# A change to a kernel

A Trainium2 kernel in raw Bass. Each change is traced through the code before it is run; then its result is given, and at the end why.

## The inputs

From the reference program:

~~~python
kernel_name = 'mk_adaln_attn_ffn_d1_seqx_r8_28af5c'
~~~

The reference program's inputs, by name, type and shape:

~~~text
x: float32 [16, 128, 128]
cond_1024: float32 [16, 128]
L0_cond_gate_w: float32 [384, 4]
L0_cond_gate_b: float32 [4]
L0_cond_time_w: float32 [128, 8]
L0_cond_time_b: float32 [8]
L0_cond_ew1: float32 [4, 128, 512]
L0_cond_eb1: float32 [4, 512]
L0_cond_ew2: float32 [4, 512, 128]
L0_cond_eb2: float32 [4, 128]
L0_cond_sw1: float32 [128, 512]
L0_cond_sb1: float32 [512]
L0_cond_sw2: float32 [512, 128]
L0_cond_sb2: float32 [128]
L0_attn_in_proj_w: float32 [772, 128]
L0_attn_conv_w: float32 [512, 4]
L0_attn_conv_b: float32 [512]
L0_attn_dt_bias: float32 [4]
L0_attn_A_log: float32 [4]
L0_attn_D: float32 [4]
L0_attn_norm_w: float32 [256]
L0_attn_out_proj_w: float32 [128, 256]
L0_cond2_weight_matrix: float32 [256, 128]
L0_cond2_W_proj: float32 [128, 128]
L0_cond2_b_proj: float32 [128]
L0_ffn_w1: float32 [512, 128]
L0_ffn_b1: float32 [512]
L0_ffn_w2: float32 [128, 512]
L0_ffn_b2: float32 [128]
~~~

## The kernel

This version passes the check below. Parts that the changes do not touch are left out, as marked.

~~~python
import concourse.bass as bass
from concourse import mybir
from contextlib import ExitStack
import math
class Order:
    def __init__(self, eng, sem):
        self.eng, self.sem, self.count = eng, sem, 0
    def step(self, ins):
        self.count += 1
        ins.then_inc(self.sem, 1)
        return self.count
    def wait(self, mark=None):
        self.eng.wait_ge(self.sem, self.count if mark is None else mark)
    def link(self, ins):
        self.step(ins)
        self.wait()
def build(nc, x, cond, gate_w, gate_b, time_w, time_b, ew1, eb1, ew2, eb2, sw1, sb1, sw2, sb2,
# ... lines 18 to 24 left out
    AX = mybir.AxisListType
    P = 128
    B, L, DM = x.shape
# ... lines 28 to 30 left out
    DI = out_w.shape[1]
    JI = DI // P
    NH = dt_bias.shape[0]
    HD = DI // NH
    CD = conv_w.shape[0]
    JC = CD // P
    KW = conv_w.shape[1]
    F = f_w1.shape[0]
    FC = F // P
    GB = 4
    NG = B // GB
    GT = GB * L
    GP = GB // 2
    L3 = L // 3
    EPS = 1e-5
# ... lines 46 to 48 left out
    GR = GB * NH
    XS, WS, CS, IS = 8.0, 1024.0, 8.0, 64.0
    XC = JI
    ctx = ExitStack()
    with ctx:
        def sb(name, shape, dt=f32):
            return ctx.enter_context(nc.sbuf_tensor(name, shape, dt))
        def sem(name):
            return ctx.enter_context(nc.semaphore(name))
        bank = [ctx.enter_context(nc.psum_tensor(f"bank{i}", [P, 512], f32)) for i in range(8)]
# ... lines 59 to 154 left out
        dt_all = sb("dt_all", [P, B, NH])
        dA_all = sb("dA_all", [P, GR])
# ... lines 157 to 162 left out
        x_dt = sb("x_dt", [P, GB, DI])
# ... lines 164 to 166 left out
        y_ms = sb("y_ms", [P, GB])
# ... lines 168 to 180 left out
        wmean = sb("wmean", [P, 2])
        wscale = sb("wscale", [P, 2])
        ssq = sb("ssq", [P, 2, 2, GB])
        amax = sb("amax", [P, 2, 2, GB])
        ms = sb("ms", [P, 2, 2, GB])
        rr = sb("rr", [P, 2, 2, GB])
        cl = sb("cl", [P, 2, 2, GB])
        inv = sb("inv", [P, 2, 2, GB])
# ... lines 189 to 195 stand in the diff
        q1 = sb("q1", [P, GT], bf16)
        q1_T = sb("q1_T", [P, GT], bf16)
        h_sq = sb("h_sq", [P, F])
        q2 = sb("q2", [P, GB, F], bf16)
        q2_T = sb("q2_T", [P, GB, F], bf16)
        y_out = sb("y_out", [P, GB, DM])
        names = """proj_in shared_in experts_in down_s_in downs_in bias_in in_in ffn_in gate_in mix_in rows_in
            dA_out dA_in out_sent v_order p_order ident_ready idle_ready consts
# ... lines 204 to 207 left out
            c_T_psum c_hi_ready c_lo_ready dt_psum dt_in dt_exp dt_w dt_ln dt_mul dA_ready dA_T_psum dA_row_ready dA_psum D_diag_ready
            in_psum in_hi_ready in_ready in_tap_ready out_ready
# ... lines 210 to 217 stand in the diff
        ROWS = 5
        LAST = NG - 1
        def col(c, n=1):
            return cols[:, c:c + n]
        IN_PARTS = ((slice(0, X0), bank[7][:, 0:X0]), (slice(X0, TAP0), bank[6][:, DI:2 * DI]),
                    (slice(TAP0, TAP0 + 2 * BC), bank[4][:, :]), (slice(TAP0 + 2 * BC, TAP0 + 4 * BC), bank[5][:, :]))
        def grp(t, g):
            return t[:, g * GB:(g + 1) * GB, :].rearrange("p b d -> p (b d)")
        def ffn_bank(g, b):
# ... lines 227 to 232 stand in the diff
            return bank[c % 2] if g else bank[(0, 1, 2, 0)[c]]
        def done(g, p=None):
            return g + 1 if p is None else LAST + 1 + p
        def batches(p=None):
            return range(GB) if p is None else range(2 * p, 2 * p + 2)
        def span(p=None):
            return slice(0, GB) if p is None else slice(2 * p, 2 * p + 2)
        def over(p=None, n=DM):
            return slice(0, GB * n) if p is None else slice(2 * p * n, (2 * p + 2) * n)
# ... lines 242 to 245 left out
        def _(sp):
# ... lines 247 to 256 left out
            for lo in (0, 32, 64):
                for dst, src in ((b2_rows[lo:lo + E, :], eb2),
                                 (b2_rows[lo + E:lo + E + 1, :], sb2.rearrange("(c p) -> c p", p=P))):
                    sp.dma_start(dst, src).then_inc(s["bias_in"], 16)
            for dst, src in ((in_nat[:, :, :], in_w[0:6 * P, :].rearrange("(c p) d -> p c d", p=P)),
# ... lines 262 to 267 left out
                sp.dma_start(dst, src).then_inc(s["in_in"], 16)
            for dst, src in ((w1_nat[:, :, :], f_w1.rearrange("(c p) d -> p c d", p=P)), (w2_nat[:, :], f_w2),
                             (b1_sb[:, :], f_b1.partition_broadcast(P)), (b2_sb[:, :], f_b2.partition_broadcast(P))):
                sp.dma_start(dst, src).then_inc(s["ffn_in"], 16)
            sp.dma_start(proj_sb[:, :], proj_w).then_inc(s["proj_in"], 16)
            def spread_decays(g):
# ... lines 274 to 276 left out
                if g:
                    sp.wait_ge(s["scan_done"], g * GB)
                sp.dma_start(dA_bc[:, :, :].rearrange("p b n -> p (b n)"),
                             dA_dram[g, :].partition_broadcast(P)).then_inc(s["dA_in"], 16)
            def send(g, p=None):
# ... lines 282 to 288 stand in the diff
                    send(g - 2)
            send(LAST - 2)
            send(LAST - 1)
            for p in range(GP):
                send(LAST, p)
            sp.wait_ge(s["out_sent"], 16 * (LAST + GP))
        @block.gpsimd
        def _(pool):
# ... lines 297 to 312 left out
            order.wait()
# ... lines 314 to 321 left out
            order.wait()
# ... lines 323 to 325 left out
            order.wait()
            pool.sem_inc(s["consts"], 1)
            order.step(pool.tensor_copy(identb[:, :], ident[:, :]))
            order.wait()
# ... lines 330 to 333 left out
            order.wait()
# ... lines 335 to 342 left out
            def residual(g):
                pool.wait_ge(s["y_added"], (g + 1) * GB)
                pool.wait_ge(s["dA_ready"], g + 1)
# ... lines 346 to 359 left out
            def times_D(g):
                pool.wait_ge(s["x_ready"], (g + 1) * XC)
                if g:
                    pool.wait_ge(s["y_g_ready"], g * GP)
# ... lines 364 to 368 left out
            def norm_power(g, p=None):
                pool.wait_ge(s["ms_ready"], done(g, p))
                pool.tensor_tensor(y_r[:, span(p)], y_ms[:, span(p)], minus_half[:, span(p)], ALU.pow)\
                    .then_inc(s["yr_ready"], 1)
            def add_b2(g):
                pool.wait_ge(s["r_grp_ready"], (g + 1) * GB)
                pool.tensor_tensor(res[:, g * GB:(g + 1) * GB, :], r_grp[:, :, :],
                                   b2_sb[:, :].unsqueeze(1).broadcast_to([P, GB, DM]), ALU.add)\
                    .then_inc(s["res_b2_ready"], 1)
            def quant_power(g, k, p=None):
                pool.wait_ge(s[f"ssq{k + 1}"], g * GB + batches(p).stop)
                order.link(pool.tensor_scalar(ms[:, g % 2, k, span(p)], ssq[:, g % 2, k, span(p)], EPS * (DM, F)[k], None,
# ... lines 381 to 386 stand in the diff
            order.link(pool.tensor_copy(b2_first[64:NR, :], b2_rows[64:NR, :]))
            order.link(pool.tensor_tensor(b2_parts[64:NR, :], b2_rows[64:NR, :], b2_first[64:NR, :], ALU.subtract))
# ... lines 389 to 392 left out
            for k in range(KW):
# ... lines 394 to 411 left out
            f, m = LAST - 1, LAST
            norm_power(m, 0)
# ... lines 414 to 419 stand in the diff
            quant_power(m, 1, 1)
        @block.scalar
        def _(act):
# ... lines 423 to 425 left out
            for src, c in small:
                act.dma_start(rows[c:c + src.shape[0], :], src).then_inc(s["rows_in"], 16)
            assert len(small) == ROWS
            for dst, src in ((time_w_sb[:, :], time_w),
# ... lines 430 to 432 left out
                act.dma_start(dst, src).then_inc(s["gate_in"], 16)
# ... lines 434 to 456 left out
            def shared_gelu(g, c):
# ... lines 458 to 460 left out
                act.activation(hid_s[:, g % 2, c, :], shared_bank(g, c)[:, :], ACT.Gelu_apprx_tanh, bias=col(C_SB1 + c),
                               scale=1.0 / (XS * WS)).then_inc(s["gelu_s_done"], 1)
            def slot_gelu(g, u):
# ... lines 464 to 467 left out
                for c in range(HC):
                    at = slice(c * L, (c + 1) * L)
                    ins = act.activation(hid[:, u % 4, at], bank[u % 2][:, at], ACT.Gelu_apprx_tanh,
                                         bias=slot_bias[:, b, k, c:c + 1], scale=1.0 / (XS * WS))
                ins.then_inc(s["gelu_done"], 1)
            def copy_shared(g):
                act.wait_ge(s["down_s_done"], g + 1)
                if g:
                    act.wait_ge(s["c_T_psum"], g * GP)
                    act.wait_ge(s["res_ready"], g)
                act.copy(c_grp[:, :, :].rearrange("p b d -> p (b d)"), bank[3][:, :]).then_inc(s["y_s_copied"], 1)
            def first_parts(g, p):
                act.wait_ge(s["c_T_psum"], g * GP + p + 1)
                act.activation(c_hi[:, g * GT + 2 * p * L:g * GT + (2 * p + 2) * L], bank[2 + p][:, 0:2 * L], ACT.Copy,
                               scale=CS).then_inc(s["c_hi_ready"], 1)
            def in_first(n):
                at, src = IN_PARTS[n]
                act.wait_ge(s["in_psum"], n + 1)
                act.activation(in_hi[:, at], src, ACT.Copy, scale=IS).then_inc(s["in_hi_ready"], 1)
# ... lines 487 to 505 left out
            def decay_exp(g):
                act.wait_ge(s["dt_mul"], g + 1)
                act.activation(dA_all[:, :], dt_t[0][:, :], ACT.Exp, scale=-1.0).then_inc(s["dt_exp"], 1)
            def last_tap(g, j):
                act.wait_ge(s["xr_psum"], g * XC + j + 1)
                if g:
                    act.wait_ge(s["xs_T_psum"], g * GP)
# ... lines 513 to 515 left out
            def silu_x(g, j):
                act.wait_ge(s["x_conv_ready"], g * XC + j + 1)
                act.activation(xbc[:, j, :], xbc[:, j, :], ACT.Silu, bias=col(C_CB + j),
                               scale=1.0 / (CS * IS)).then_inc(s["x_ready"], 1)
            def silu_bc(g, n):
# ... lines 521 to 523 left out
                act.activation(xbc[:, JI + n, :], bank[n][:, :], ACT.Silu, bias=col(C_CB + JI + n),
                               scale=1.0 / (CS * IS)).then_inc(s["bc_ready"], 1)
            def silu_z(g, j):
                act.wait_ge(s["z_psum"], g * JI + j + 1)
                if g:
                    act.wait_ge(s["y_g_ready"], g * GP)
                act.activation(z_act[:, j, :], bank[j][:, :], ACT.Silu, scale=1.0 / (CS * IS)).then_inc(s["z_ready"], 1)
# ... lines 531 to 535 left out
            def squares(g, p):
                act.wait_ge(s["y_g_ready"], g * GP + p + 1)
                if g:
                    act.wait_ge(s["ss_psum"], g)
                act.activation(y_sq[:, :, pair_cols(p)], y_g[:, :, pair_cols(p)], ACT.Square).then_inc(s["y_sq_ready"], 1)
            def copy_r_T(g, p=None):
                act.wait_ge(s["rT_psum"], done(g, p))
                if g:
                    act.wait_ge(s["e_psum"], g)
                src = bank[5][:, :] if p is None else bank[2 + p][:, 0:2 * L]
                act.copy(r_T[:, over(p, L)], src).then_inc(s["rT_ready"], 1)
            def copy_e(g, p=None):
                act.wait_ge(s["e_psum"], done(g, p))
                if g:
                    act.wait_ge(s["q1_ready"], g)
                src = bank[4][:, :] if p is None else bank[4 + p][:, 0:2 * DM]
                act.copy(e_grp[:, span(p), :].rearrange("p b d -> p (b d)"), src).then_inc(s["e_ready"], 1)
            def squares_1(g, p=None):
                act.wait_ge(s["e_ready"], done(g, p))
                for b in batches(p):
                    act.activation(e_sq[:, b * DM:(b + 1) * DM], e_grp[:, b, :], ACT.Square,
                                   accum_out=ssq[:, g % 2, 0, b:b + 1])\
                        .then_inc(s["ssq1"], 1)
            def copy_q1_T(g, p=None):
                act.wait_ge(s["q1T_psum"], done(g, p))
                if g:
                    act.wait_ge(s["h_psum"], g * GB)
                if p is None:
                    act.copy(q1_T[:, :], bank[7][:, 0:GT // 2].bitcast(bf16)).then_inc(s["q1T_ready"], 1)
                else:
                    act.activation(q1_T[:, over(p, L)], bank[p][:, 0:2 * L], ACT.Copy, bias=-MAGIC)\
                        .then_inc(s["q1T_ready"], 1)
            def gelu(g, b):
                act.wait_ge(s["h_pre_ready"], g * GB + b + 1)
                act.activation(h_of(g)[:, b, :], h_of(g)[:, b, :], ACT.Gelu).then_inc(s["h_act_ready"], 1)
            def squares_2(g, b):
                act.wait_ge(s["h_act_ready"], g * GB + b + 1)
                if g + b:
                    act.wait_ge(s["ssq2"], g * GB + b)
                act.activation(h_sq[:, :], h_of(g)[:, b, :], ACT.Square,
                               accum_out=ssq[:, g % 2, 1, b:b + 1]).then_inc(s["ssq2"], 1)
            def copy_q2_T(g, b):
                act.wait_ge(s["q2T_psum"], g * GB + b + 1)
# ... lines 579 to 584 stand in the diff
            for c in range(HC):
                shared_gelu(0, c)
# ... lines 587 to 607 left out
            for g in range(NG):
# ... lines 609 to 648 left out
                copy_r_T(g)
# ... lines 650 to 655 left out
                first_parts(e, 1)
                if e < LAST:
# ... lines 658 to 676 stand in the diff
            squares_2(f, 2)
            copy_q1_T(m, 1)
            squares_2(f, 3)
            for p in range(GP):
                for b in batches(p):
                    gelu(m, b)
                for b in batches(p):
# ... lines 684 to 690 stand in the diff
            order = Order(dve, s["v_order"])
            v, link = nc.vector, order.link
# ... lines 693 to 715 left out
            v.memset(q2_T[:, 0, :], 0.0).then_inc(s["idle_ready"], 1)
# ... lines 717 to 724 left out
            order.wait()
# ... lines 726 to 739 left out
            v.tensor_reduce(gmax[:, :], gl[:, :], AX.X, ALU.max, negate=True).then_inc(s["gl_ready"], 1)
# ... lines 741 to 759 left out
            order.wait()
# ... lines 761 to 784 left out
            order.wait()
# ... lines 786 to 790 left out
            order.wait()
# ... lines 792 to 799 left out
            def add_slots(g, p):
                dve.wait_ge(s["y_s_copied"], g + 1)
                dve.wait_ge(s["down_done"], g * U + 4 * p + 4)
                order.wait(w_slot_at)
                at = bank[2 + p][:, :].rearrange("q (b k d) -> q b k d", k=K, d=DM)
                first = []
                for k in range(K):
                    for b in range(2):
                        if k:
                            order.wait(first[b])
# ... lines 810 to 816 left out
            def second_parts(g, p):
                dve.wait_ge(s["c_hi_ready"], g * GP + p + 1)
# ... lines 819 to 822 left out
            def in_second(n):
                at, src = IN_PARTS[n]
# ... lines 825 to 827 left out
            def out_weights():
# ... lines 829 to 831 left out
                for h in range(NH):
                    lo = h % 2 * HD
                    order.step(v.tensor_copy(D_col[lo:lo + HD, h // 2:h // 2 + 1], D_all[lo:lo + HD, h:h + 1]))
                order.wait()
                dve.sem_inc(s["out_ready"], 1)
            def weight_means():
# ... lines 838 to 844 stand in the diff
                link(v.tensor_copy(uw[:, :], bank[6][0:B, 0:P]))
                exact_parts(uw[:, :], uw_rest, uw_parts, B)
                for k in range(3):
                    order.step(v.tensor_copy(uw_rows[32 * k:32 * k + B, :], uw_parts[:, k, :]))
                order.wait()
                dve.sem_inc(s["uw_ready"], 1)
            def steps(g):
                return dt_all[:, g * GB:(g + 1) * GB, :].rearrange("p b h -> p (b h)")
# ... lines 853 to 863 left out
            def step_sums(g):
                dve.wait_ge(s["dt_exp"], 2 * g + 2)
                v.tensor_scalar(dt_t[2][:, :], dt_t[1][:, :], 1.0, None, ALU.add).then_inc(s["dt_w"], 1)
# ... lines 867 to 869 left out
            def step_decays(g):
# ... lines 871 to 874 left out
                v.tensor_tensor(dt_t[0][:, :].rearrange("p (b h) -> p b h", h=NH), dt_all[:, g * GB:(g + 1) * GB, :],
                                A_pos[:, :].unsqueeze(1).broadcast_to([P, GB, NH]), ALU.mult).then_inc(s["dt_mul"], 1)
            def decay_starts(g):
                dve.wait_ge(s["dt_exp"], 2 * g + 3)
                v.memset(dA_all[0:1, :], 0.0).then_inc(s["dA_ready"], 1)
# ... lines 880 to 884 left out
            def conv_x(g, k):
                back = KW - 1 - k
                for j in range(XC):
                    if k == KW - 2:
                        dve.wait_ge(s["x_tap_ready"], g * XC + j + 1)
                    else:
                        order.wait(tap_at[j])
                    acc = xbc[:, j, :].rearrange("p (b t) -> p b t", t=L)[:, :, back:]
                    raw = bank[4 + j][:, :].rearrange("p (b t) -> p b t", t=L)[:, :, 0:L - back]
                    ins = v.scalar_tensor_tensor(out=acc, in0=raw, scalar=conv_w_sb[:, j, k:k + 1], in1=acc,
                                                 op0=ALU.mult, op1=ALU.add)
                    if k:
                        tap_at[j] = order.step(ins)
                    else:
                        ins.then_inc(s["x_conv_ready"], 1)
            tap_at = {}
            def x_times_dt(g, p):
                dve.wait_ge(s["xs_T_psum"], g * GP + p + 1)
                if g:
                    dve.wait_ge(s["y_psum"], g * GB)
                dtb = dt_all[:, g * GB + 2 * p:g * GB + 2 * p + 2, :].rearrange("p b h -> p (b h)")
                v.tensor_tensor(x_dt[:, 2 * p:2 * p + 2, :].rearrange("p b (h q) -> p (b h) q", q=HD),
                                bank[5 - p][:, :].rearrange("p (m q) -> p m q", q=HD),
                                dtb.unsqueeze(2).broadcast_to([P, 2 * NH, HD]),
                                ALU.mult).then_inc(s["x_dt_ready"], 1)
            def scan(g, b):
                if b == 0:
                    dve.wait_ge(s["consts"], 2)
                    if g:
# ... lines 914 to 920 stand in the diff
                v.tensor_tensor_scan(out=mixer[:, b, :], data0=decays,
                                     data1=ident4[:, :, :].rearrange("p h t -> p (h t)"), initial=0.0,
                                     op0=ALU.mult, op1=ALU.add).then_inc(s["scan_done"], 1)
            def mix(g, b):
                dve.wait_ge(s["scan_done"], g * GB + b + 1)
                dve.wait_ge(s["g_copied"], g + 1)
                v.tensor_tensor(mixer[:, b, :].rearrange("p (h t) -> p h t", t=L),
                                mixer[:, b, :].rearrange("p (h t) -> p h t", t=L),
                                g_sb[:, b * L:(b + 1) * L].unsqueeze(1).broadcast_to([P, NH, L]),
                                ALU.mult).then_inc(s["mix_ready"], 1)
            def gate_y(g, p):
                dve.wait_ge(s["z_ready"], (g + 1) * JI)
                dve.wait_ge(s["y_psum"], g * GB + 2 * p + 2)
                if g:
                    dve.wait_ge(s["out_proj_psum"], g)
                    dve.wait_ge(s["y_sq_ready"], g * GP)
                at = pair_cols(p)
                y = bank[4 + p][:, :].rearrange("q (j n) -> q j n", j=JI)
                if g < LAST:
                    dve.wait_ge(s["xD_ready"], g + 1)
                    link(v.tensor_tensor(y_g[:, :, at], y, xD[:, :, at], ALU.add))
                    y = y_g[:, :, at]
                v.tensor_tensor(y_g[:, :, at], y, z_act[:, :, at], ALU.mult).then_inc(s["y_g_ready"], 1)
            def sum_halves(g, p):
# ... lines 945 to 954 stand in the diff
                dve.wait_ge(s["res_ready"], g + 1)
                if g:
                    dve.wait_ge(s["rT_psum"], g)
                    dve.wait_ge(s["res_b2_ready"], g)
                for b in batches(p):
                    src = bank[4][:, b * DM:(b + 1) * DM] if p is None else bank[p][:, b % 2 * DM:(b % 2 + 1) * DM]
# ... lines 961 to 974 stand in the diff
                at = span(p)
                dve.wait_ge(s[f"rr{k + 1}"], done(g, p))
                order.wait(inv_at[g, k, p])
# ... lines 978 to 990 stand in the diff
                    ins = v.tensor_scalar(q1_f[:, b * DM:(b + 1) * DM], e_grp[:, b, :],
                                          qm[:, g % 2, 0, b:b + 1], MAGIC, ALU.mult, ALU.add)
                    if not as_f32(g, 0):
                        order.step(ins)
                if not as_f32(g, 0):
                    order.wait()
                    if g:
                        dve.wait_ge(s["q1T_psum"], g)
                    ins = v.tensor_scalar(q1[:, over(p)], q1_f[:, over(p)], MAGIC, None, ALU.subtract)
# ... lines 1000 to 1014 stand in the diff
                    .then_inc(s["q2_f_ready"], 1)
            def whole_2(g, b):
                dve.wait_ge(s["q2_f_ready"], g * GB + b + 1)
                if g:
                    dve.wait_ge(s["q2T_psum"], g * GB)
                v.tensor_scalar(q2[:, b, :], h_of(g)[:, b, :], MAGIC, None, ALU.subtract).then_inc(s["q2_ready"], 1)
            def copy_q2_T(g, b):
                dve.wait_ge(s["q2T_psum"], g * GB + b + 1)
                if g:
# ... lines 1024 to 1040 stand in the diff
            in_second(0)
            in_second(1)
            out_weights()
# ... lines 1044 to 1050 left out
            for g in range(NG):
# ... lines 1052 to 1054 left out
                    scales_in(f, 0)
                step_sums(g)
                step_decays(g)
# ... lines 1058 to 1065 stand in the diff
                decay_rows(g)
                conv_x(g, 1)
                conv_x(g, 0)
                if f >= 0:
                    for b in range(GB):
                        scale_h(f, b)
                scan(g, 0)
                scan(g, 1)
                x_times_dt(g, 0)
# ... lines 1075 to 1101 left out
                mean_square(g)
                if f >= 0:
                    round_2(f, 2)
                    round_2(f, 3)
                    whole_2(f, 2)
# ... lines 1107 to 1113 stand in the diff
                if f >= 0:
                    copy_q2_T(f, 2)
                    copy_q2_T(f, 3)
                largest_1(g)
                inverses(g, 0)
                add_slots(e, 1)
                second_parts(e, 1)
# ... lines 1121 to 1165 stand in the diff
            for p in range(GP):
# ... lines 1167 to 1182 stand in the diff
        def _(pe):
            mm, tr = pe.matmul, pe.transpose
            def keep_busy(n, w, moving):
                for _ in range(n):
                    mm(bank[0][:, :], w, moving, start=True, stop=True)
            idle = q2_T[:, 0, 0:P], q2_T[:, 0, :]
# ... lines 1189 to 1288 left out
            def project_dt(g):
                pe.wait_ge(s["in_ready"], 1)
                pe.wait_ge(s["c_lo_ready"], g * GP + 2)
                w = slice(DI, DI + NH)
                for b in range(GB):
                    at = slice(g * GT + b * L, g * GT + (b + 1) * L)
# ... lines 1295 to 1307 stand in the diff
                pe.wait_ge(s["dA_ready"], g + 1)
                tr(bank[3][0:GR, 128:128 + L], dA_all[:, :], ident[:, :]).then_inc(s["dA_T_psum"], 1)
            def x_proj(g, j):
                if g:
                    pe.wait_ge(s["rT_ready"], g)
                    pe.wait_ge(s["e_ready"], g)
                pe.wait_ge(s["in_ready"], len(IN_PARTS))
                w, at = slice(X0 + j * P, X0 + (j + 1) * P), slice(g * GT, (g + 1) * GT)
                three(bank[4 + j][:, :], in_hi[:, w], in_lo[:, w], c_hi[:, at], c_lo[:, at]).then_inc(s["xr_psum"], 1)
            def conv_proj(g, n, taps):
                if taps[0] == 0:
                    if g < LAST:
                        pe.wait_ge(s["gelu_s_done"], (g + 1) * HC + 3 + n)
                    else:
                        pe.wait_ge(s["gelu_done"], g * U + U - 1 + n)
                dst = bank[n][:, :].rearrange("p (b t) -> p b t", t=L)
                hi = c_hi[:, g * GT:(g + 1) * GT].rearrange("p (b t) -> p b t", t=L)
                lo = c_lo[:, g * GT:(g + 1) * GT].rearrange("p (b t) -> p b t", t=L)
                for k in taps:
                    w0 = TAP0 + (KW - 1 - k) * BC + n * P
                    w = slice(w0, w0 + P)
                    to, of = slice(k, L), slice(0, L - k)
                    mm(dst[:, :, to], in_hi[:, w], hi[:, :, of], start=(k == 0), stop=False)
                    mm(dst[:, :, to], in_hi[:, w], lo[:, :, of], start=False, stop=False)
                    ins = mm(dst[:, :, to], in_lo[:, w], hi[:, :, of], start=False, stop=(k == KW - 1))
                if taps[-1] == KW - 1:
                    ins.then_inc(s["bc_psum"], 1)
# ... lines 1335 to 1338 left out
            def transpose_x(g, p):
                pe.wait_ge(s["x_ready"], (g + 1) * XC)
                for b in range(2):
                    for j in range(JI):
                        ins = tr(bank[5 - p][:, (b * JI + j) * P:(b * JI + j + 1) * P],
                                 xbc[:, j, (2 * p + b) * L:(2 * p + b + 1) * L], ident[:, :])
                ins.then_inc(s["xs_T_psum"], 1)
            def c_dot_b(g):
# ... lines 1347 to 1349 left out
                else:
                    pe.wait_ge(s["c_lo_ready"], g * GP + 1)
# ... lines 1352 to 1355 left out
            def heads(g, b):
                p = b // 2
                pe.wait_ge(s["x_dt_ready"], g * GP + 2)
                if g == LAST and b % 2 == 0:
                    pe.wait_ge(s["D_diag_ready"], JI)
                    for j in range(JI):
                        mm(bank[4 + p][:, j * 2 * L:(j + 1) * 2 * L], D_diag[:, j, :], xbc[:, j, pair_cols(p)],
                           start=(j == 0), stop=False)
                pe.wait_ge(s["mix_ready"], g * GB + b + 1)
                for h in range(NH):
                    lo = h % 2 * HD
                    at = (h // 2 * 2 + b % 2) * L
                    ins = mm(bank[4 + p][lo:lo + HD, at:at + L], x_dt[:, b, h * HD:(h + 1) * HD],
                             mixer[:, b, h * L:(h + 1) * L], start=(g < LAST),
                             stop=(g < LAST or b % 2 == 1 and h >= NH - 2))
                ins.then_inc(s["y_psum"], 1)
            def out_proj(g, p):
                pe.wait_ge(s["y_g_ready"], g * GP + p + 1)
# ... lines 1374 to 1381 left out
            def sum_squares(g, p=None):
                if p is None:
                    pe.wait_ge(s["y_g_ready"], (g + 1) * GP)
                    pe.wait_ge(s["y_sum_ready"], (g + 1) * GP)
# ... lines 1386 to 1388 left out
                else:
                    pe.wait_ge(s["y_sq_ready"], g * GP + p + 1)
# ... lines 1391 to 1394 left out
                ins.then_inc(s["ss_psum"], 1)
            def transpose_r(g, p=None):
                pe.wait_ge(s["r_grp_ready"], g * GB + batches(p).stop)
                if p is None:
                    pe.wait_ge(s["ms_ready"], g + 1)
# ... lines 1400 to 1402 left out
                ins.then_inc(s["rT_psum"], 1)
            def mix_condition(g, p=None):
# ... lines 1405 to 1407 left out
                else:
                    pe.wait_ge(s["y_g_ready"], g * GP + p + 1)
# ... lines 1410 to 1415 left out
            def mix_product(g, p=None):
                to = bank[4][:, :] if p is None else bank[4 + p][:, 0:2 * P]
                pe.wait_ge(s["rT_ready"], done(g, p))
# ... lines 1419 to 1421 left out
                ins.then_inc(s["e_psum"], 1)
            def transpose_q1(g, p=None):
                pe.wait_ge(s["q1_ready"], done(g, p))
                if p is not None:
                    pe.wait_ge(s["r_grp_ready"], g * GB + batches(p).stop)
                elif g:
                    pe.wait_ge(s["y_out_ready"], g)
# ... lines 1429 to 1436 left out
                ins.then_inc(s["q1T_psum"], 1)
            def ffn_up(g, b):
                pe.wait_ge(s["q1T_ready"], done(g, b // 2 if g == LAST else None))
                if g == LAST:
                    pe.wait_ge(s["e_ready"], done(g, b // 2))
                else:
                    if b >= 2:
# ... lines 1444 to 1449 stand in the diff
                pe.wait_ge(s["q2_f_ready" if as_f32(g, 1) else "q2_ready"], g * GB + b + 1)
                if g == LAST or b < 2:
                    pe.wait_ge(s["h_pre_ready"], (g + 1) * GB)
                else:
                    pe.wait_ge(s["q2T_ready"], g * GB + b - 1)
                for c in range(FC):
                    if as_f32(g, 1):
                        ins = tr(ffn_bank(g, b)[:, c * L:(c + 1) * L], h_of(g)[:, b, c * P:(c + 1) * P], ident[:, :])
                    else:
                        ins = tr(ffn_bank(g, b)[:, c * L // 2:(c + 1) * L // 2].bitcast(bf16),
                                 q2[:, b, c * P:(c + 1) * P], identb[:, :])
                ins.then_inc(s["q2T_psum"], 1)
# ... lines 1462 to 1474 stand in the diff
            pe.wait_ge(s["up_lo_ready"], 1)
            for c in range(3):
                shared_up(0, c)
            pe.wait_ge(s["spread_ready"], 1)
            mm(bank[3][:, 0:B * (K * E + K)], ones[0:B, :], spread[:, :, :].rearrange("k b e -> k (b e)"),
# ... lines 1480 to 1504 left out
            tr(bank[7][:, DI:DI + NH], in_nat_dt[:, :], ident[0:NH, 0:NH]).then_inc(s["in_psum"], 1)
# ... lines 1506 to 1528 left out
            mm(bank[7][:, 0:2], ones[:, :], wsum[:, :], start=True, stop=True).then_inc(s["sum_psum"], 1)
# ... lines 1530 to 1541 left out
            for g in range(NG):
# ... lines 1543 to 1554 left out
                else:
                    pe.wait_ge(s["out_ready"], 1)
                    pe.wait_ge(s["proj_in"], 16)
                    mm(bank[6][:, 0:B], proj_sb[:, :], col(C_COND, B), start=True, stop=True).then_inc(s["u_psum"], 1)
# ... lines 1559 to 1575 left out
                if f < 0:
                    pe.wait_ge(s["u_ready"], 1)
                    pe.wait_ge(s["mix_in"], 16)
                    mm(bank[6][0:B, 0:P], u_T[:, :], mix_sb[:, 0, :], start=True, stop=True).then_inc(s["uw_psum"], 1)
# ... lines 1580 to 1601 left out
                else:
                    pe.wait_ge(s["uw_ready"], 1)
                    for k, q in enumerate((w1_q, w2_q)):
                        pe.wait_ge(s["w_q_ready"], k + 1)
                        for c in range(FC):
                            src = q[:, c, :] if k == 0 else q[:, c * P:(c + 1) * P]
# ... lines 1608 to 1625 left out
                    shared_up(e + 1, 2)
                transpose_c(e, 1)
# ... lines 1628 to 1653 stand in the diff
                transpose_r(m, p)
            for p in range(GP):
                mix_product(m, p)
            keep_busy(6, identb[:, :], w1_qT[:, :])
            for p in range(GP):
                transpose_q1(m, p)
                for b in batches(p):
                    ffn_up(m, b)
# ... lines 1662 to 1690 left out
~~~

## The check

Each version is built for the chip and then run in the instruction-level simulator with its race detector on. The run must end, and the outputs must be finite and agree with the reference within bounds. A version can fail by a data race, a semaphore race, a deadlock, NaN or inf, wrong values, a read of memory that it has not written, or a refusal by the build. The simulator fills memory that was never written with NaN and refuses most reads of bytes that still belong to an earlier tile.

## Change 1, to the kernel above

~~~diff
--- before.py
+++ after.py
@@ -189,7 +189,7 @@
         qm = sb("qm", [P, 2, 2, GB])
         qs = sb("qs", [P, 2, 2, GB])
         qk = sb("qk", [P, 2, 2, GB])
-        wmean_127 = sb("wmean_127", [P, 2])
+        wmean_root = sb("wmean_root", [P, 2])
         e_grp = sb("e_grp", [P, GB, DM])
         e_sq = sb("e_sq", [P, GT])
         q1_f = sb("q1_f", [P, GT])
@@ -210,8 +210,8 @@
             abs_done sum_psum wmean_ready w_q_ready w_qT_psum w_qT_ready
             xr_psum x_tap_ready x_conv_ready x_ready bc_psum bc_ready z_psum z_ready xD_ready xs_T_psum x_dt_ready g_psum g_copied scan_done mix_ready
             y_psum y_g_ready y_sq_ready y_sum_ready ss_psum ms_ready yr_ready out_proj_psum r_grp_ready res_b2_ready
-            rT_psum rT_ready e_psum e_ready ssq1 rr1 q1_ready q1T_psum q1T_ready h_psum h_pre_ready h_act_ready
-            ssq2 rr2 q2_f_ready q2_ready q2T_psum q2T_ready o_psum y_out_ready""".split()
+            rT_psum rT_ready e_psum e_ready ssq1 amax1 rr1 qk1 q1_ready q1T_psum q1T_ready h_psum h_pre_ready h_act_ready
+            ssq2 amax2 rr2 qk2 q2_f_ready q2_ready q2T_psum q2T_ready q2T_last_ready o_psum y_out_ready""".split()
         s = {n: sem(n) for n in names}
         x_in = [sem(f"x_in{g}") for g in range(NG)]
         X_BANK = (7, 4, 5, 6)
@@ -227,6 +227,10 @@
             return bank[(2, 4, 3, 5)[b]] if g == LAST else bank[6 + b % 2]
         def h_of(g):
             return dA_bc if g == LAST else h_buf
+        def out_of(g):
+            return e_sq[:, :].rearrange("p (b d) -> p b d", d=DM) if g == LAST else y_out
+        def decay_bank(b):
+            return bank[(3, 2, 6, 3)[b]]
         def as_f32(g, k):
             return g >= LAST - k
         def shared_bank(g, c):
@@ -282,7 +286,7 @@
                 sp.wait_ge(s["y_out_ready"], done(g, p))
                 at = batches(p)
                 sp.dma_start(out[g * GB + at.start:g * GB + at.stop, :, :].rearrange("b t d -> t b d"),
-                             y_out[:, span(p), :]).then_inc(s["out_sent"], 16)
+                             out_of(g)[:, span(p), :]).then_inc(s["out_sent"], 16)
             for g in range(LAST):
                 spread_decays(g)
                 if g >= 2:
@@ -381,6 +385,12 @@
                                               ALU.add))
                 pool.tensor_tensor(rr[:, g % 2, k, span(p)], ms[:, g % 2, k, span(p)], minus_half[:, span(p)], ALU.pow)\
                     .then_inc(s[f"rr{k + 1}"], 1)
+                pool.wait_ge(s[f"rr{k + 1}"], done(g, p) if k == 0 or g == LAST else g + 1)
+                pool.wait_ge(s[f"amax{k + 1}"], done(g, p) if k == 0 else g * GB + batches(p).stop)
+                order.link(pool.tensor_tensor(qs[:, g % 2, k, span(p)], amax[:, g % 2, k, span(p)], rr[:, g % 2, k, span(p)],
+                                              ALU.mult))
+                pool.tensor_scalar(qk[:, g % 2, k, span(p)], qs[:, g % 2, k, span(p)], 1e-5 / math.sqrt((DM, F)[k]),
+                                   wmean_root[:, k:k + 1], ALU.max, ALU.mult).then_inc(s[f"qk{k + 1}"], 1)
             pool.wait_ge(s["bias_in"], 16 * 7)
             for lo in (0, 32):
                 order.link(pool.tensor_copy(b2_parts[lo:lo + E + 1, :], b2_rows[lo:lo + E + 1, :]))
@@ -414,6 +424,7 @@
             norm_power(m, 1)
             quant_power(m, 0, 0)
             quant_power(m, 0, 1)
+            pool.wait_ge(s["h_psum"], m * GB + 1)
             add_b2(m)
             quant_power(f, 1)
             quant_power(m, 1, 0)
@@ -579,6 +590,19 @@
                 if g:
                     act.wait_ge(s["o_psum"], g)
                 act.activation(q2_T[:, b, :], ffn_bank(g, b)[:, :], ACT.Copy, bias=-MAGIC).then_inc(s["q2T_ready"], 1)
+            def mean_square(g, p):
+                act.wait_ge(s["ss_psum"], done(g, p))
+                act.activation(y_ms[:, span(p)], bank[p][:, 2 * DM:2 * DM + 2], ACT.Copy, scale=1.0 / DI, bias=EPS)\
+                    .then_inc(s["ms_ready"], 1)
+            def x_times_dt(g, p):
+                act.wait_ge(s["xs_T_psum"], g * GP + p + 1)
+                act.wait_ge(s["y_psum"], g * GB)
+                for b in batches(p):
+                    for h in range(NH):
+                        at = slice(b % 2 * DI + h * HD, b % 2 * DI + (h + 1) * HD)
+                        ins = act.activation(x_dt[:, b, h * HD:(h + 1) * HD], bank[5 - p][:, at], ACT.Copy,
+                                             scale=dt_all[:, g * GB + b, h:h + 1])
+                ins.then_inc(s["x_dt_ready"], 1)
             def condition():
                 act.wait_ge(s["u_psum"], 1)
                 act.activation(u_T[:, :], bank[6][:, 0:B], ACT.Gelu, bias=col(C_PB)).then_inc(s["u_ready"], 1)
@@ -658,19 +682,23 @@
                     shared_gelu(e + 1, 2)
                     shared_gelu(e + 1, 3)
             f, m = LAST - 1, LAST
+            x_times_dt(m, 0)
+            x_times_dt(m, 1)
             act.preload_act_table_set("gelu_and_others")
+            gelu(f, 0)
+            gelu(f, 1)
             squares(m, 0)
             squares(m, 1)
-            gelu(f, 0)
-            gelu(f, 1)
+            mean_square(m, 0)
+            gelu(f, 2)
+            mean_square(m, 1)
+            gelu(f, 3)
             copy_r_T(m, 0)
-            copy_r_T(m, 1)
             copy_e(m, 0)
             squares_1(m, 0)
+            copy_r_T(m, 1)
             copy_e(m, 1)
             squares_1(m, 1)
-            gelu(f, 2)
-            gelu(f, 3)
             squares_2(f, 0)
             squares_2(f, 1)
             copy_q1_T(m, 0)
@@ -684,7 +712,7 @@
                     squares_2(m, b)
             for b in range(GB):
                 copy_q2_T(f, b)
-            for b in batches(1):
+            for b in range(3):
                 copy_q2_T(m, b)
         @block.vector
         def _(dve):
@@ -838,7 +866,8 @@
                 dve.wait_ge(s["sum_psum"], 1)
                 link(v.tensor_scalar(wmean[:, :], bank[7][:, 0:2], 1.0 / (F * DM), 1e-5, ALU.mult, ALU.max))
                 link(v.reciprocal(wscale[:, :], wmean[:, :]))
-                link(v.tensor_scalar(wmean_127[:, :], wmean[:, :], 1.0 / 127.0, None, ALU.mult))
+                for k in range(2):
+                    link(v.tensor_scalar(wmean_root[:, k:k + 1], wmean[:, k:k + 1], math.sqrt((DM, F)[k]) / 127.0, None, ALU.mult))
                 dve.sem_inc(s["wmean_ready"], 1)
             def condition_parts():
                 dve.wait_ge(s["uw_psum"], 1)
@@ -914,7 +943,7 @@
                         dve.wait_ge(s["y_psum"], g * GB)
                 if g == LAST:
                     dve.wait_ge(s["dA_psum"], b + 1)
-                    decays = bank[3 - b % 2][:, :]
+                    decays = decay_bank(b)[:, :]
                 else:
                     dve.wait_ge(s["dA_in"], 16 * (g + 1))
                     decays = dA_bc[:, b, :]
@@ -945,10 +974,9 @@
                 dve.wait_ge(s["y_sq_ready"], g * GP + p + 1)
                 at = pair_cols(p)
                 v.tensor_tensor(y_sq[:, 0, at], y_sq[:, 0, at], y_sq[:, 1, at], ALU.add).then_inc(s["y_sum_ready"], 1)
-            def mean_square(g, p=None):
-                dve.wait_ge(s["ss_psum"], done(g, p))
-                src = bank[5][:, 0:GB] if p is None else bank[p][:, 2 * DM:2 * DM + 2]
-                v.tensor_scalar(y_ms[:, span(p)], src, 1.0 / DI, EPS, ALU.mult, ALU.add).then_inc(s["ms_ready"], 1)
+            def mean_square(g):
+                dve.wait_ge(s["ss_psum"], g + 1)
+                v.tensor_scalar(y_ms[:, :], bank[5][:, 0:GB], 1.0 / DI, EPS, ALU.mult, ALU.add).then_inc(s["ms_ready"], 1)
             def add_residual(g, p=None):
                 dve.wait_ge(s["out_proj_psum"], done(g, p))
                 dve.wait_ge(s["yr_ready"], done(g, p))
@@ -961,14 +989,14 @@
                     v.scalar_tensor_tensor(out=r_grp[:, b, :], in0=src,
                                            scalar=y_r[:, b:b + 1], in1=res[:, g * GB + b, :],
                                            op0=ALU.mult, op1=ALU.add).then_inc(s["r_grp_ready"], 1)
-            amax_at, inv_at, qm_at = {}, {}, {}
+            inv_at, qm_at = {}, {}
             def largest_1(g, p=None):
                 dve.wait_ge(s["e_ready"], done(g, p))
-                amax_at[g, 0, p] = order.step(v.tensor_reduce(amax[:, g % 2, 0, span(p)], e_grp[:, span(p), :], AX.X,
-                                                              ALU.max, apply_absolute_value=True))
+                v.tensor_reduce(amax[:, g % 2, 0, span(p)], e_grp[:, span(p), :], AX.X, ALU.max, apply_absolute_value=True)\
+                    .then_inc(s["amax1"], 1)
             def inverses(g, k, p=None):
                 at = span(p)
-                order.wait(amax_at[g, k, p])
+                dve.wait_ge(s[f"amax{k + 1}"], done(g, p) if k == 0 else g * GB + batches(p).stop)
                 link(v.tensor_scalar(cl[:, g % 2, k, at], amax[:, g % 2, k, at], 1.0 / 127.0, 1e-32, ALU.mult, ALU.max))
                 inv_at[g, k, p] = order.step(v.reciprocal(inv[:, g % 2, k, at], cl[:, g % 2, k, at]))
             def scales_in(g, k, p=None):
@@ -978,13 +1006,6 @@
                 qm_at[g, k, p] = order.step(v.scalar_tensor_tensor(
                     out=qm[:, g % 2, k, at], in0=rr[:, g % 2, k, at], scalar=127.0 / 1e-5 * math.sqrt((DM, F)[k]),
                     in1=inv[:, g % 2, k, at], op0=ALU.mult, op1=ALU.min))
-            def scales_out(g, k, p=None):
-                at = span(p)
-                link(v.scalar_tensor_tensor(out=qs[:, g % 2, k, at], in0=amax[:, g % 2, k, at],
-                                            scalar=math.sqrt((DM, F)[k]), in1=rr[:, g % 2, k, at],
-                                            op0=ALU.mult, op1=ALU.mult))
-                link(v.tensor_scalar(qk[:, g % 2, k, at], qs[:, g % 2, k, at], 1e-5, wmean_127[:, k:k + 1],
-                                     ALU.max, ALU.mult))
             def round_1(g, p=None):
                 order.wait(qm_at[g, 0, p])
                 for b in batches(p):
@@ -1000,15 +1021,15 @@
                 ins.then_inc(s["q1_ready"], 1)
             def scale_h(g, b):
                 dve.wait_ge(s["h_psum"], g * GB + b + 1)
+                dve.wait_ge(s["qk1"], done(g, b // 2 if g == LAST else None))
                 if 0 < g < LAST:
                     dve.wait_ge(s["q2_ready"], g * GB)
                 v.scalar_tensor_tensor(out=h_of(g)[:, b, :], in0=ffn_bank(g, b)[:, :], scalar=qk[:, g % 2, 0, b:b + 1],
                                        in1=b1_sb[:, :], op0=ALU.mult, op1=ALU.add).then_inc(s["h_pre_ready"], 1)
             def largest_2(g, b):
                 dve.wait_ge(s["h_act_ready"], g * GB + b + 1)
-                mark = order.step(v.tensor_reduce(amax[:, g % 2, 1, b:b + 1], h_of(g)[:, b, :], AX.X, ALU.max,
-                                                  apply_absolute_value=True))
-                amax_at[g, 1, None] = amax_at[g, 1, b // 2] = mark
+                v.tensor_reduce(amax[:, g % 2, 1, b:b + 1], h_of(g)[:, b, :], AX.X, ALU.max, apply_absolute_value=True)\
+                    .then_inc(s["amax2"], 1)
             def round_2(g, b, p=None):
                 order.wait(qm_at[g, 1, p])
                 v.tensor_scalar(h_of(g)[:, b, :], h_of(g)[:, b, :], qm[:, g % 2, 1, b:b + 1], MAGIC, ALU.mult, ALU.add)\
@@ -1024,17 +1045,18 @@
                     dve.wait_ge(s["o_psum"], g)
                 if as_f32(g, 1):
                     v.tensor_scalar(q2_T[:, b, :], ffn_bank(g, b)[:, :], MAGIC, None, ALU.subtract)\
-                        .then_inc(s["q2T_ready"], 1)
+                        .then_inc(s["q2T_last_ready"], 1)
                 else:
                     v.tensor_copy(q2_T[:, b, :], ffn_bank(g, b)[:, 0:F // 2].bitcast(bf16)).then_inc(s["q2T_ready"], 1)
             def output(g, p=None):
                 dve.wait_ge(s["o_psum"], done(g, p))
+                dve.wait_ge(s["qk2"], done(g, p))
                 dve.wait_ge(s["res_b2_ready"], g + 1)
-                if g:
+                if 0 < g < LAST:
                     dve.wait_ge(s["out_sent"], g * 16)
                 for b in batches(p):
                     at = slice(b * DM, (b + 1) * DM) if p is None else slice(b % 2 * DM, (b % 2 + 1) * DM)
-                    ins = v.scalar_tensor_tensor(out=y_out[:, b, :], in0=bank[7 if p is None else 6 + p][:, at],
+                    ins = v.scalar_tensor_tensor(out=out_of(g)[:, b, :], in0=bank[7 if p is None else p][:, at],
                                                  scalar=qk[:, g % 2, 1, b:b + 1], in1=res[:, g * GB + b, :],
                                                  op0=ALU.mult, op1=ALU.add)
                 ins.then_inc(s["y_out_ready"], 1)
@@ -1058,8 +1080,6 @@
                 if f >= 0:
                     round_1(f)
                 decay_starts(g)
-                if f >= 0:
-                    scales_out(f, 0)
                 conv_x(g, 2)
                 if g == LAST:
                     break
@@ -1107,7 +1127,6 @@
                     whole_2(f, 3)
                 add_residual(g)
                 if f >= 0:
-                    scales_out(f, 1)
                     copy_q2_T(f, 0)
                     copy_q2_T(f, 1)
                 second_parts(e, 0)
@@ -1121,45 +1140,41 @@
                 if f >= 0:
                     output(f)
             f, m = LAST - 1, LAST
+            conv_x(m, 1)
+            conv_x(m, 0)
             scan(m, 0)
             scan(m, 1)
-            conv_x(m, 1)
-            conv_x(m, 0)
             scan(m, 2)
+            mix(m, 0)
+            mix(m, 1)
             scan(m, 3)
-            x_times_dt(m, 0)
-            x_times_dt(m, 1)
-            for b in range(GB):
-                mix(m, b)
+            mix(m, 2)
+            mix(m, 3)
+            scale_h(f, 0)
+            scale_h(f, 1)
             gate_y(m, 0)
             gate_y(m, 1)
-            scale_h(f, 0)
-            mean_square(m, 0)
-            scale_h(f, 1)
-            mean_square(m, 1)
+            scale_h(f, 2)
+            scale_h(f, 3)
             add_residual(m, 0)
             add_residual(m, 1)
-            scale_h(f, 2)
-            scale_h(f, 3)
+            largest_2(f, 0)
             largest_1(m, 0)
             inverses(m, 0, 0)
             largest_1(m, 1)
             inverses(m, 0, 1)
-            largest_2(f, 0)
             scales_in(m, 0, 0)
             round_1(m, 0)
             scales_in(m, 0, 1)
             round_1(m, 1)
-            scales_out(m, 0, 0)
-            scales_out(m, 0, 1)
             largest_2(f, 1)
+            largest_2(f, 2)
             scale_h(m, 0)
             scale_h(m, 1)
-            largest_2(f, 2)
+            largest_2(f, 3)
+            inverses(f, 1)
             scale_h(m, 2)
             scale_h(m, 3)
-            largest_2(f, 3)
-            inverses(f, 1)
             scales_in(f, 1)
             for b in range(GB):
                 round_2(f, b)
@@ -1167,16 +1182,11 @@
                 for b in batches(p):
                     largest_2(m, b)
                 inverses(m, 1, p)
-            scales_out(f, 1)
-            for p in range(GP):
                 scales_in(m, 1, p)
                 for b in batches(p):
                     round_2(m, b, p)
-            scales_out(m, 1, 0)
-            for b in batches(0):
-                copy_q2_T(m, b)
             output(f)
-            scales_out(m, 1, 1)
+            copy_q2_T(m, 3)
             output(m, 0)
             output(m, 1)
         @block.tensor
@@ -1295,13 +1305,14 @@
                     ins = three(bank[3][:, b * NH:(b + 1) * NH], c_hi[:, at], c_lo[:, at], in_hi[:, w], in_lo[:, w])
                 ins.then_inc(s["dt_psum"], 1)
             def broadcast_dA(b):
-                if b < 2:
-                    pe.wait_ge(s["dA_ready"], LAST + 1)
-                else:
-                    pe.wait_ge(s["scan_done"], LAST * GB + b - 1)
+                pe.wait_ge(s["dA_ready"], LAST + 1)
+                if b == 2:
+                    pe.wait_ge(s["q2T_ready"], (LAST - 1) * GB)
+                if b == 3:
+                    pe.wait_ge(s["scan_done"], LAST * GB + 1)
                 for h in range(NH):
                     r = b * NH + h
-                    ins = mm(bank[3 - b % 2][:, h * L:(h + 1) * L], dA_all[:, r:r + 1].broadcast_to([P, P]),
+                    ins = mm(decay_bank(b)[:, h * L:(h + 1) * L], dA_all[:, r:r + 1].broadcast_to([P, P]),
                              ident[:, :], start=True, stop=True)
                 ins.then_inc(s["dA_psum"], 1)
             def transpose_dA(g):
@@ -1444,6 +1455,8 @@
                         pe.wait_ge(s["h_pre_ready"], g * GB + b - 1)
                     elif g:
                         pe.wait_ge(s["q2T_ready"], g * GB)
+                if g == LAST - 1 and b == 0:
+                    pe.wait_ge(s["scan_done"], LAST * GB + 3)
                 mm(ffn_bank(g, b)[:, :], q1_T[:, b * L:(b + 1) * L], w1_qT[:, :], start=True, stop=True)\
                     .then_inc(s["h_psum"], 1)
             def transpose_q2(g, b):
@@ -1462,13 +1475,13 @@
             def ffn_down(g, p=None):
                 if p is None:
                     pe.wait_ge(s["q2T_ready"], (g + 1) * GB)
-                else:
-                    pe.wait_ge(s["y_out_ready"], g)
                 for n, b in enumerate(batches(p)):
-                    if p is not None:
+                    if p is not None and b == GB - 1:
+                        pe.wait_ge(s["q2T_last_ready"], 1)
+                    elif p is not None:
                         pe.wait_ge(s["q2T_ready"], g * GB + b + 1)
                     for c in range(FC):
-                        ins = mm(bank[7 if p is None else 6 + p][:, n * DM:(n + 1) * DM], q2_T[:, b, c * L:(c + 1) * L],
+                        ins = mm(bank[7 if p is None else p][:, n * DM:(n + 1) * DM], q2_T[:, b, c * L:(c + 1) * L],
                                  w2_qT[:, c, :], start=(c == 0), stop=(c == FC - 1))
                 ins.then_inc(s["o_psum"], 1)
             pe.wait_ge(s["x_lo_ready"], 1)
@@ -1628,26 +1641,28 @@
                 if e < LAST:
                     shared_up(e + 1, 3)
             f, m = LAST - 1, LAST
+            conv_proj(m, 1, range(KW))
             broadcast_dA(0)
             broadcast_dA(1)
-            conv_proj(m, 1, range(KW))
+            broadcast_dA(2)
             transpose_q1(f)
             z_proj(m, 0)
             z_proj(m, 1)
-            broadcast_dA(2)
+            broadcast_dA(3)
             c_dot_b(m)
-            broadcast_dA(3)
+            transpose_x(m, 0)
+            transpose_x(m, 1)
             ffn_up(f, 0)
             ffn_up(f, 1)
-            transpose_x(m, 0)
-            transpose_x(m, 1)
-            for b in range(GB):
-                heads(m, b)
+            heads(m, 0)
+            heads(m, 1)
+            heads(m, 2)
+            heads(m, 3)
+            ffn_up(f, 2)
+            ffn_up(f, 3)
             for p in range(GP):
                 out_proj(m, p)
                 sum_squares(m, p)
-            ffn_up(f, 2)
-            ffn_up(f, 3)
             for p in range(GP):
                 mix_condition(m, p)
             for p in range(GP):
~~~

### Trace

1. Hunks in order.
- `wmean_127` becomes `wmean_root`.
- Semaphores `amax1/2`, `qk1/2` and `q2T_last_ready` are added.
- `out_of(LAST)` is `e_sq`; `decay_bank` is (3,2,6,3); `send` reads `out_of`.
- Pool `quant_power` now also makes `qs` and `qk`; a wait on `h_psum` precedes `add_b2(m)`.
- ScalarE gains `mean_square` and `x_times_dt` for m, gets a new tail order, and runs `copy_q2_T(m, 0..2)`.
- VectorE: `scales_out` is gone, `largest_*` increment semaphores, `scale_h` and `output` wait on `qk`, the tail is reordered, and `output(m,p)` reads bank p.
- TensorE: `broadcast_dA` waits change, `ffn_up(f,0)` gets a `scan_done` wait, `ffn_down(m,p)` goes to bank p, and the tail is reordered.

2. Arithmetic of `qk`. Old: max(amax·√D·rr, 1e-5)·wmean/127. New: max(amax·rr, 1e-5/√D)·(wmean·√D/127). These are equal. `wmean_root` columns 0 and 1 are both written by the `for k in range(2)` loop, each through `link`. Does Pool read them too early? `quant_power` waits for `amax1`, first raised by VectorE `largest_1(0)`. If `weight_means` is called before the loop, as its place among the setup helpers suggests, its links have already drained; the call line is left out.

3. Slot reuse, parity g%2. Pool writes `qk[g%2,0]` after `amax1 >= g+1`. VectorE `scale_h(g-2)` sits in iteration g-1, ahead of `largest_1(g)`, and the Trainium skill gives VectorE a strict FIFO. Reverse direction: `largest_1(g)` overwrites the amax that Pool read for g-2, but `scale_h(g-2)` waited for `qk1 >= g-1`. For k=1, `output(g-2)` waits for `qk2 >= g-1` and runs in iteration g-1, before `largest_2(g,·)`. Group m-2 is output inside the loop and f-1 likewise, so both parities close.

4. Counts. `amax1`: LAST increments, then LAST+1 and LAST+2 from the halves, equal to `done(m,p)`. `amax2`: four per group; `inverses(m,1,0)` asks m·4+2, issued after `largest_2(m,1)`. `rr2` for f asks g+1 = LAST, for m LAST+1 and LAST+2. `qk1`/`qk2` rise once per call in the same order. Pool waits on its own `rr` before multiplying, which closes the read-after-write.

5. `x_times_dt` on ScalarE. It reads banks 5 and 4 after `xs_T_psum`, and writes `x_dt` after `y_psum >= m*GB`, when heads(f) are finished. The scale operand `dt_all[..., h:h+1]` is [P,1] fp32, a form the activation accepts; the bias is immediate. Are the `dt_all` bytes written? `decay_exp(m)` waited for `dt_mul`, whose instruction reads `dt_all` on VectorE. Its call is among unseen ScalarE lines, but VectorE `decay_starts(m)` needs `dt_exp >= 2g+3`, and x_conv, x_ready and `xs_T_psum` follow it. That closes the order without the unseen call. `heads` waits for `x_dt_ready >= m*GP+2`, so both halves are read before the D_diag matmuls overwrite banks 4 and 5.

6. `mean_square` on ScalarE reads two columns of bank p after `ss_psum >= done(m,p)`. VectorE reads bank p only after `yr_ready`, which follows `ms_ready`; TensorE is by then in bank 1 or elsewhere. No two engines share bank p at once. `y_ms` was last read by Pool for f, ordered through yr, r_grp, rT_psum and ScalarE's `copy_r_T(f)`.

7. Decay banks. broadcast 0 goes to bank 3, 1 to bank 2, 2 to bank 6, 3 to bank 3. Bank 3 reuse waits for `scan_done >= LAST*4+1`, scan 0. Bank 6 waits for `q2T_ready >= (LAST-1)*4`, so the transposes of f-1 are out. `ffn_up(f,0)` writes bank 6 after `scan_done >= LAST*4+3`, which is scan 2, its reader. `ffn_up(f,1)` uses bank 7, after `q1T_ready`. Does `c_dot_b(m)`, between broadcast 3 and the bank 6 write, use bank 6, 2 or 3? Its bank line is left out. The old order put it just before a bank 2 decay write and just after a bank 3 one, which argues against those two, and no `g_copied` wait is printed in `ffn_up(f,0)`.

8. Cycle search over the tail. VectorE: conv, scan 0, 1, 2, mix 0, 1, scan 3. scan 2 needs broadcast 2, which is not behind any scan. mix 0 needs `g_copied`, hence `c_dot_b(m)` after broadcast 3, which needs only scan 0. transpose_x needs x_ready, fed by conv, which is first. `scale_h(f,0)` needs ffn_up(f,0), needing scan 2: earlier. heads needs mixes, earlier than scale_h. ScalarE gelu(f,0) precedes squares(m,0), and scale_h(f,0) precedes gate_y(m,0): consistent. ffn_up(f,2) and (f,3) need `h_pre_ready` f·4+1 and f·4+2, both before gate_y. gelu(f,2) needs scale_h(f,2), which precedes add_residual(m).

9. ScalarE now does copy_e(m,0) before copy_r_T(m,1). TensorE runs both transpose_r, then mix_product(m,0), which needs only rT LAST+1. It completes e_psum; then copy_r_T(m,1) releases mix_product(m,1). No cycle.

10. Pool waits for `h_psum >= m*4+1`. ffn_up(m,0) needs q1T from round_1(m,0), fed by rr1 from `quant_power(m,0,0)`, earlier in Pool. ScalarE squares_2(f,0..1) precede copy_q1_T(m,0) and need nothing later from Pool. scales_in(f,1) on VectorE comes after scale_h(m,3), and that waits only on qk1. It closes.

11. q2_T. ScalarE raises `q2T_ready` to m·4+3; VectorE raises `q2T_last_ready` once. In the loop VectorE copies only groups up to LAST-2, where `as_f32(g,1)` is false, so no stray increment. ffn_down(m,1): b=2 asks m·4+3, b=3 asks last 1. Both copy paths wait for `o_psum >= m`, after ffn_down(f) has read q2_T.

12. Banks 0 and 1 for ffn_down(m,p). The last readers were copy_q1_T(m,p) on ScalarE; ffn_up(m) waits for q1T_ready before that. output(f) reads bank 7, which m no longer writes, so bank 7 no longer needs the `y_out_ready` wait. `keep_busy` writes bank 0; the printed call precedes transpose_q1(m,0) and follows mix_product, hence every reader of residual and squares. Whether another stands between ffn_down(m,0) and output(m,0) is in omitted lines.

13. `e_sq` as output. [P,512] fp32 holds 4×128. squares_1(m,p) wrote it before ssq1, then rr1, then VectorE scales_in, then output. `y_out` for f is guarded by `out_sent >= (LAST-1)*16`, with exactly LAST-1 DMAs issued by then. The final wait is still for all LAST+GP.

14. Weighing. Every printed new access has an ordering line and no cycle appears. The riskiest is decay 2 in bank 6, closed by `pe.wait_ge(s["scan_done"], LAST * GB + 3)` before ffn_up(f,0). Residual doubt lies in the unseen bank of `c_dot_b` and possible tail `keep_busy` calls on bank 0. The forecast is a pass.

Verdict before the run: it passes the check (chance of passing: 77 in 100).

### Result

The version passed the check. It also gave the right result on a Trainium2 chip.

## Why change 1 passed

A near version failed with a semaphore race:

~~~text
SemaphoreRace: PE (I-5107) waits for semaphore $226 q2T_ready >= 15, which can be met by Activation (I-969) (incremented it to 15) and also by DVE (I-1854) (incremented it to 16): on hardware the wait may pass after either.
~~~

From that version to this one:

~~~diff
--- before.py
+++ after.py
@@ -212,5 +212,5 @@
             y_psum y_g_ready y_sq_ready y_sum_ready ss_psum ms_ready yr_ready out_proj_psum r_grp_ready res_b2_ready
             rT_psum rT_ready e_psum e_ready ssq1 amax1 rr1 qk1 q1_ready q1T_psum q1T_ready h_psum h_pre_ready h_act_ready
-            ssq2 amax2 rr2 qk2 q2_f_ready q2_ready q2T_psum q2T_ready o_psum y_out_ready""".split()
+            ssq2 amax2 rr2 qk2 q2_f_ready q2_ready q2T_psum q2T_ready q2T_last_ready o_psum y_out_ready""".split()
         s = {n: sem(n) for n in names}
         x_in = [sem(f"x_in{g}") for g in range(NG)]
@@ -1046,5 +1046,5 @@
                 if as_f32(g, 1):
                     v.tensor_scalar(q2_T[:, b, :], ffn_bank(g, b)[:, :], MAGIC, None, ALU.subtract)\
-                        .then_inc(s["q2T_ready"], 1)
+                        .then_inc(s["q2T_last_ready"], 1)
                 else:
                     v.tensor_copy(q2_T[:, b, :], ffn_bank(g, b)[:, 0:F // 2].bitcast(bf16)).then_inc(s["q2T_ready"], 1)
@@ -1477,5 +1477,7 @@
                     pe.wait_ge(s["q2T_ready"], (g + 1) * GB)
                 for n, b in enumerate(batches(p)):
-                    if p is not None:
+                    if p is not None and b == GB - 1:
+                        pe.wait_ge(s["q2T_last_ready"], 1)
+                    elif p is not None:
                         pe.wait_ge(s["q2T_ready"], g * GB + b + 1)
                     for c in range(FC):
~~~

In change 1 the last group's `q2_T` copies are split between two engines. ScalarE runs `copy_q2_T(m, b)` for `range(3)` and VectorE runs `copy_q2_T(m, 3)`. Neither the copy of batch 2 nor the copy of batch 3 waits for the other.

In the near version both raised `q2T_ready`. The message prints a wait for 15, which is `g * GB + b + 1` with GB = 4, g = 3, b = 2. It names Activation (I-969) raising the count to 15 and DVE (I-1854) raising it to 16. If VectorE's increment lands before ScalarE's third, the count is 15 with batch 2 uncopied, and `ffn_down` may read that slice of `q2_T` too early.

The passing version gives VectorE's copy its own `q2T_last_ready`, and TensorE waits on it only under `b == GB - 1`. For this group `q2T_ready` is then raised by ScalarE alone, in queue order, to 13, 14 and 15.

VectorE's other increments are for groups 0 and 1. ScalarE's copies for group 2 wait for `o_psum`, which follows `ffn_down` of group 1 and its wait for 8.

The deciding rule comes from the message: a wait that increments of two unordered engines can meet may pass after either. In the kernel before the change, VectorE copied batches 0 and 1 and ScalarE the `batches(1)` pair. There `ffn_down` first waited for `y_out_ready`, raised by `output(f)`, which stood after VectorE's copies in its queue.

The trace in hindsight. The forecast was right. Step 11 decided it: it counted ScalarE's increments up to m·4+3, gave VectorE's single one to `q2T_last_ready`, and ruled out a stray increment. The weighing in step 14 still ranked bank 6 as riskiest.

Step 10 is false in "that waits only on qk1": `scale_h` also has `dve.wait_ge(s["h_psum"], g * GB + b + 1)`. No cycle follows, since ScalarE's `squares_2(f, 0)` to `squares_2(f, 2)` and both `copy_q1_T(m, p)` need nothing from Pool later than `quant_power(m, 0, 1)`, which stands before its new `h_psum` wait.

Step 3 is false in "Group m-2 is output inside the loop and f-1 likewise, so both parities close": f is m-1, so f-1 is group m-2 itself and covers only one parity. The parity of f needs group f-2, which is also output inside the loop, so the conclusion stands.

Step 7 guessed the bank of `c_dot_b` from the old order, step 12 left other `keep_busy` calls open, and step 2 assumed where `weight_means` is called. The passing run shows no fault from these in the simulator, and the chip run gave the right result.

To carry over. When the copies of one group are split between two engines, check every wait on their shared semaphore. If an increment that a wait does not count is ordered neither after that wait nor after the increments that the wait counts, an intermediate count does not say which copy is done; a semaphore for each engine, as here, or an ordering wait cures it.
